# A change to a kernel

A Trainium2 kernel in raw Bass. Each change is traced through the code before it is run; then its result is given, and at the end why.

## The inputs

The reference program's inputs, by name, type and shape:

~~~text
r_x: float32 [1024, 2048]
ids: int32 [1024, 4]
tbl_0: float32 [10000, 4]
tbl_1: float32 [10000, 4]
tbl_2: float32 [100000, 4]
tbl_3: float32 [1000, 4]
W_top1: float32 [2560, 512]
b_top1: float32 [512]
W_top2: float32 [512, 256]
b_top2: float32 [256]
W_top3: float32 [256, 1]
L0_rec_er_W1: float32 [2048, 2048]
L0_rec_er_b1: float32 [2048]
L0_rec_er_g1: float32 [2048]
L0_rec_er_be1: float32 [2048]
L0_rec_er_W2: float32 [2048, 2048]
L0_rec_er_b2: float32 [2048]
L0_rec_ei_W1: float32 [2048, 2048]
L0_rec_ei_b1: float32 [2048]
L0_rec_ei_g1: float32 [2048]
L0_rec_ei_be1: float32 [2048]
L0_rec_ei_W2: float32 [2048, 2048]
L0_rec_ei_b2: float32 [2048]
L0_rec_Wq_r: float32 [512, 512]
L0_rec_bq_r: float32 [512]
L0_rec_Wq_i: float32 [512, 512]
L0_rec_bq_i: float32 [512]
L0_rec_Wk_r: float32 [512, 512]
L0_rec_bk_r: float32 [512]
L0_rec_Wk_i: float32 [512, 512]
L0_rec_bk_i: float32 [512]
L0_rec_Wv_r: float32 [512, 512]
L0_rec_bv_r: float32 [512]
L0_rec_Wv_i: float32 [512, 512]
L0_rec_bv_i: float32 [512]
L0_rec_Wo_r: float32 [512, 512]
L0_rec_bo_r: float32 [512]
L0_rec_Wo_i: float32 [512, 512]
L0_rec_bo_i: float32 [512]
L0_rec_int_Wr: float32 [4, 512, 512]
L0_rec_int_Wi: float32 [4, 512, 512]
L0_rec_meas_Mr: float32 [512, 512]
L0_rec_meas_Mi: float32 [512, 512]
L0_rec_post_W: float32 [512, 512]
L0_rec_post_b: float32 [512]
L0_rec_post_g: float32 [512]
L0_rec_post_be: float32 [512]
~~~

## The kernel

This version passes the check below. Parts that the changes do not touch are left out, as marked.

~~~python
import concourse.bass as bass
from concourse import mybir
from contextlib import ExitStack
F32 = mybir.dt.float32
F32R = mybir.dt.float32r
I32 = mybir.dt.int32
ACT = mybir.ActivationFunctionType
ALU = mybir.AluOpType
AX = mybir.AxisListType
P = 128
B = 1024
HALVES = 2
HB = B // HALVES
BT = HB // P
# ... lines 15 to 19 left out
D = 512
KD = D // P
N = 4
H = 8
HD = D // H
OC = N * D // P
UNIT = 1024
EPS = 1e-5
U_ENC1 = HC * KX * 512 // UNIT
U_TOP = KX // 2 * 512 // UNIT
U_ENC2 = OC * KH * P // UNIT
U_PASS = U_ENC1 + U_TOP + U_ENC2
U_X = KX * HB // UNIT
# ... lines 33 to 39 left out
C_QKVO = 2 * C_ENC
C_TOP1 = C_QKVO + 8 * KD
C_TOP2 = C_TOP1 + KD
C_W3 = C_TOP2 + 2
C_POST = C_W3 + 2
C_ALL = C_POST + 2 * KD
T = B // P
SUB = P // 32
CH = T * KD
Q_R, Q_I, K_R, K_I, V_R, V_I, O_R, O_I = range(8)
SOFT_STEPS = 7
ORDER = (Q_R, K_R, K_I, Q_I)
U_A = U_X + HALVES * U_HALF
U_B = U_A + RAW * T
STEPS = 2 * T
W_COLS = D // 2
ST_A = 16 + HALVES * 2 * (OC + 4) // 2 * 16
def build(nc, x_units, w_units, b1, cols, eye, mask_d, ids, tbls, int_w, meas_w, post_w, post_b, topz_w, top2_w,
          s_T, top_part, at_T, y):
    with ExitStack() as ctx:
        def sb(name, shape, dt, where=ctx):
            return where.enter_context(nc.sbuf_tensor(name, shape, dt))
        def sem(name):
            return ctx.enter_context(nc.semaphore(name))
        ps = ctx.enter_context(nc.psum_tensor("ps", [P, 8, 512], F32))
        colt = sb("colt", [P, C_ALL], F32)
# ... lines 66 to 71 stand in the diff
        x_lo = sb("x_lo", [P, KX, HB], F32R, strm)
        enc = ctx.enter_context(ExitStack())
        h = sb("h", [P, BT, HID], F32, enc)
        x_raw = h[:, :, :].rearrange("p t d -> p (t d)").rearrange("p (k b) -> p k b", k=KX)
        hT_hi = sb("hT_hi", [P, KH, HB], F32R, enc)
        hT_lo = sb("hT_lo", [P, KH, HB], F32R, enc)
        w_hi = [sb(f"w_hi{i}", [P, UNIT], F32R, enc) for i in range(SPLIT)]
        w_lo = [sb(f"w_lo{i}", [P, UNIT], F32R, enc) for i in range(SPLIT)]
        gel = [sb(f"gel{i}", [P, HB], F32, enc) for i in range(2)]
        stage = [sb(f"stage{i}", [P, HB], F32, enc) for i in range(2)]
        b1row = [sb(f"b1row{i}", [P, 512], F32, enc) for i in range(2)]
        stats = sb("stats", [P, BT, HC, 6], F32, enc)
        meanvar = sb("meanvar", [P, BT, 2], F32, enc)
        std = sb("std", [P, 3, BT], F32, enc)
        enc.close()
        att = ctx.enter_context(ExitStack())
        s_hi = [sb("s_hi0", [P, 2, KD, 512], F32R, att)]
        s_lo = [sb("s_lo0", [P, 2, KD, 512], F32R, att)]
        probs = sb("probs", [P, T, H * SUB, N], F32, att)
        mask = sb("mask", [P, 32], F32, att)
        sco = ctx.enter_context(ExitStack())
# ... lines 93 to 100 stand in the diff
        red = sb("red", [P, 3, H * SUB], F32, sco)
        sco.close()
        val = ctx.enter_context(ExitStack())
        v_t = [sb(f"v_t{i}", [P, 2, H, 2, HD], F32R, val) for i in range(2)]
        o_hi = sb("o_hi", [P, 2, KD, 512], F32R, val)
        o_lo = sb("o_lo", [P, 2, KD, 512], F32R, val)
        wt = [sb(f"wt{i}", [P, 2, H, P], F32R, val) for i in range(2)]
# ... lines 108 to 116 stand in the diff
        sup = ctx.enter_context(ExitStack())
        prod = [sb(f"prod{i}", [P, N, 2, W_COLS], F32, sup) for i in range(2)]
        z_t = [sb(f"z_t{i}", [P, N, 2, D], F32, sup) for i in range(2)]
        sup_T = sb("sup_T", [P, 2, KD, B], F32, sup)
        int_a = sb("int_a", [P, 2, 2, KD, D], F32, sup)
        st_cur = [sb(f"st_cur{i}", [P, N * N], F32, sup) for i in range(2)]
        postb = sb("postb", [P, D], F32, sup)
        norm = sb("norm", [P, 4, 2], F32, sup)
        stats2 = sb("stats2", [P, T, 6], F32, sup)
        mv2 = sb("mv2", [P, T, 2], F32, sup)
        std2 = sb("std2", [P, 3, T], F32, sup)
        int_b = sb("int_b", [P, 2, 2, KD, D], F32, sup)
        at_t = [sb(f"at_t{i}", [P, 3, KD, P], F32, sup) for i in range(2)]
# ... lines 130 to 133 left out
        sup_t = [sb(f"sup_t{i}", [P, 2, D], F32, sup) for i in range(2)]
        junk = sb("junk", [P, 2, D], F32, sup)
# ... lines 136 to 173 left out
        qk_high = sem("qk_high")
        qk_low = sem("qk_low")
        neg_done = sem("neg_done")
        sc_mm = sem("sc_mm")
        sc_masked = sem("sc_masked")
        sc_sum = sem("sc_sum")
# ... lines 180 to 184 left out
        bv_high = sem("bv_high")
# ... lines 186 to 235 left out
        row_var = sem("row_var")
        row_std = sem("row_std")
        row_rstd = sem("row_rstd")
        row_ln = sem("row_ln")
        row_tr = sem("row_tr")
        z_gelu = sem("z_gelu")
        part_sum = sem("part_sum")
        t1_mm = sem("t1_mm")
        t1_sum = sem("t1_sum")
        t1_relu = sem("t1_relu")
        t2_mm = sem("t2_mm")
        t2_relu = sem("t2_relu")
# ... lines 248 to 253 stand in the diff
            pe.matmul(out, ll, rh, start=start, stop=False)
            pe.matmul(out, lh, rl, start=False, stop=False)
            return pe.matmul(out, lh, rh, start=False, stop=stop)
        def stream_before(half, e):
            return U_X + half * U_HALF + e * U_PASS
        def stream_pos(half, e, u, late=False):
            extra = 0
            if e == 1 and late:
                extra = U_X
            elif e == 1 and isinstance(u, int):
                extra = min(max(u - X_FROM, 0), U_X)
            return stream_before(half, e) + u + extra
        block = ctx.enter_context(nc.Block())
        @block.sync
        def _(sp):
            for slot in range(RAW):
                sp.sem_inc(raw_in[slot], U_X // RAW * 16)
            def load(pos, src, slot):
                sp.wait_ge(split_done, pos - RAW + 1)
                sp.dma_start(raw[slot][:, :], src).then_inc(raw_in[slot], 16)
# ... lines 274 to 300 left out
            sp.dma_start(mask[:, :], mask_d).then_inc(mask_in, 16)
# ... lines 302 to 323 left out
            def load_at(t, n):
                s = n % 2
                if not (isinstance(t, int) and t == 0 and n < 2):
# ... lines 327 to 341 left out
            sp.dma_start(postb[:, :], post_b.to_broadcast((P, D))).then_inc(fin_in["postb"], 16)
# ... lines 343 to 358 left out
        def _(act):
# ... lines 360 to 367 left out
            def landed(pos, slot):
                act.wait_ge(raw_in[slot], (pos - slot) * 4 + 16)
            def high(half, e, u, static, late=False):
# ... lines 371 to 373 left out
                act.activation(w_hi[u_slot(u, static)][:, :], raw[static % RAW][:, :], ACT.Identity).then_inc(hi_done, 1)
            def u_slot(u, static):
                return static % SPLIT
            with act.Fori(0, HALVES) as half:
                for e in range(2):
                    def it(n):
                        return half * (2 * n) + e * n
                    def store_s(oc, n, kd, en=e):
                        act.wait_ge(s_evac, half * (2 * OC) + en * OC + oc + 2)
                        dst = s_T[en, bass.ds(half * BT, BT), :, kd, n, :].rearrange("t p b -> p t b")
                        act.dma_start(dst, stage[kd % 2][:, :].rearrange("p (t b) -> p t b", t=BT)).then_inc(st_out[kd % 2], 16)
                    def first_high(hp, store=False):
                        for par in range(2):
                            for j in range(8):
# ... lines 388 to 390 left out
                                if j == 2:
                                    act.wait_ge(h_evac, it(4 * HC) + hp * 8 + par * 4 + 4)
                                    act.dma_start(b1row[par][:, :],
                                                  b1[e, bass.ds(hp * 1024 + par * 512, 512)].rearrange("(a n) -> a n", a=1).to_broadcast((P, 512))
# ... lines 395 to 413 left out
                    for k in range(KH):
# ... lines 415 to 417 left out
                        act.activation(gel[k % 2][:, :], ps[:, 4 + k % 4, :], ACT.Gelu,
                                       scale=col(e * C_ENC + C_G + k), bias=col(e * C_ENC + C_BE + k)).then_inc(gelu_done, 1)
# ... lines 420 to 427 left out
                    for oc in range(1, 8):
                        for v in range(2):
                            u = u2 + 2 * oc + 2 + v
                            if oc < 7:
# ... lines 432 to 435 left out
                                act.activation(w_hi[u % SPLIT][:, :], raw[st % RAW][:, :], ACT.Identity).then_inc(hi_done, 1)
                                if e and u - u2 >= 8:
                                    xu = u - u2 - 8
                                    landed(pos + 1, (st + 1) % RAW)
                                    act.activation(x_hi[:, 2 * xu:2 * xu + 2, :],
                                                   raw[(st + 1) % RAW][:, :].rearrange("p (k b) -> p k b", k=2),
                                                   ACT.Identity).then_inc(hi_done, 1)
# ... lines 443 to 455 left out
            def high_s(t, slot):
                for e in range(2):
                    for kd in range(KD):
                        u = e * 2 + kd // 2
                        if kd % 2 == 0:
                            act.wait_ge(raw_in[u], t * 16 + (U_A // RAW + 1) * 16)
                            if not (isinstance(t, int) and t < 2):
                                act.wait_ge(qk_mm, t * 16 - 16)
                        src = raw[u][:, kd % 2 * 512:kd % 2 * 512 + 512].rearrange("p (n s b) -> p s n b", n=N, s=SUB)
                        act.activation(s_hi[slot][:, e, kd, :].rearrange("p (s n b) -> p s n b", n=N, s=SUB), src,
                                       ACT.Identity).then_inc(s_high, 1)
            def high_qk(g, c, slot):
# ... lines 468 to 477 stand in the diff
                for c in range(KD):
                    high_qk(t * 4 + c, c, c % 2)
                    if c == 1:
                        high_s(t + 1, 1 - par)
                    if not first and c == 1:
                        act.wait_ge(soft, t * SOFT_STEPS - SOFT_STEPS + 2)
                        act.activation(mag[:, :, :], square[:, :, 0, :], ACT.Sqrt).then_inc(mag_done, 1)
                    if not first and c == 2:
                        act.wait_ge(soft, t * SOFT_STEPS - SOFT_STEPS + 4)
                        act.activation(mag[:, :, :], mag[:, :, :], ACT.Exp, scale=HD ** -0.5).then_inc(exp_done, 1)
            act.wait_ge(tr_done, 4 * KH)
            act.wait_ge(w_used, CREDIT_W + 4 * U_PASS)
# ... lines 490 to 497 left out
            act.activation(bv_hi[:, :, 0], col(C_QKVO + V_R * KD, 2 * KD), ACT.Identity).then_inc(bv_high, 1)
            act.activation(bv_hi[:, :, 1], col(C_QKVO + V_R * KD, 2 * KD), ACT.Identity).then_inc(bv_high, 1)
            def high_vo(u):
                act.wait_ge(qk_mm, 4 * CH)
                act.wait_ge(raw_in[u % RAW], ((U_B + RAW + u) // RAW + 1) * 16)
                act.activation(x_hi[:, 2 * u:2 * u + 2, :], raw[u % RAW][:, :].rearrange("p (k b) -> p k b", k=2),
                               ACT.Identity).then_inc(hi_done, 1)
# ... lines 505 to 509 left out
            act.activation(mag[:, :, :], mag[:, :, :], ACT.Exp, scale=HD ** -0.5).then_inc(exp_done, 1)
            for u in range(4, U_X):
                high_vo(u)
            def high_sv(t, e, kd):
# ... lines 514 to 517 left out
                act.activation(s_hi[0][:, e, kd, :].rearrange("p (s n b) -> p s n b", n=N, s=SUB), src,
                               ACT.Identity).then_inc(s_high, 1)
            def high_v(q, sub):
                for e in range(2):
                    act.wait_ge(v_mm, 2 * q + e + 1)
                    act.activation(v_t[sub % 2][:, 0, :, e, :], ps[:, sub % 2 * 2 + e, :].rearrange("p (h d) -> p h d", h=H),
                                   ACT.Identity).then_inc(v_high, 1)
            def high_o(q, sub):
                act.wait_ge(av_mm, 2 + q + 1)
                b = 4 + sub % 2 * 2
                for e in range(2):
                    for hh in range(2):
                        act.activation(o_hi[HD * hh:HD * hh + HD, e, :, sub * P:sub * P + P],
                                       ps[HD * e:HD * e + HD, b:b + 2, :].rearrange("p k (c z q) -> p (k c) z q", c=2, z=2)[:, :, hh, :],
                                       ACT.Identity).then_inc(o_high, 1)
            def value_tile(t, last=False):
# ... lines 534 to 538 left out
                for j in range(8):
                    act.wait_ge(wo_mm, t * 8 + j + 1)
                    act.wait_ge(at_out[j % 4], t * 32 + j // 4 * 16 + 16)
                    if isinstance(t, int) and t == 0 and j == 0:
                        act.wait_ge(bias_done, 1)
                    act.activation(out_st[j % 4][:, :].rearrange("p (n s b) -> p s n b", n=N, s=SUB),
                                   ps[:, j % 4, :].rearrange("p (s n b) -> p s n b", n=N, s=SUB), ACT.Identity,
                                   bias=bo_t[:, j:j + 1]).then_inc(wo_evac, 1)
# ... lines 547 to 554 left out
            def half(f):
                return slice(f % 2 * W_COLS, f % 2 * W_COLS + W_COLS)
            def squares(f, q, t):
                act.wait_ge(z_evac, t * 8 + 8)
                if not (isinstance(f, int) and f < 2):
# ... lines 560 to 565 left out
            def norm_squares(t, q):
                act.wait_ge(t_step, t * 4 + 4)
                if not (isinstance(t, int) and t == 0):
# ... lines 569 to 573 left out
            def evac_sup(t):
                for e in range(2):
                    act.wait_ge(st_mm, t * 2 + e + 1)
                    act.activation(sup_T[:, e, :, bass.ds(t * P, P)], ps[:, 6 + e, :].rearrange("p (k b) -> p k b", k=KD),
                                   ACT.Identity).then_inc(st_evac, 1)
            def evac_z(t, par, n):
                for e in range(2):
                    act.wait_ge(z_mm, t * 8 + 2 * n + e + 1)
                    if not (isinstance(t, int) and t < 2):
                        act.wait_ge(t_step, t * 4 - 4)
                    act.activation(z_t[par][:, n, e, :], ps[:, n % 2 * 2 + e, :], ACT.Identity).then_inc(z_evac, 1)
            def negate(t, n):
                act.wait_ge(at_in[n % 2], t * 32 + n // 2 * 16 + 16)
                act.activation(at_t[n % 2][:, 2, :, :], at_t[n % 2][:, 1, :, :], ACT.Copy, scale=-1.0).then_inc(neg2, 1)
            def sup_tile(t, par):
                now = isinstance(t, int)
# ... lines 590 to 622 left out
            def measured_squares(hf, c):
# ... lines 624 to 627 left out
                for e in range(2):
                    act.activation(sq[:, c % 2 * 2 + e, :], ps[:, c % 2 * 2 + e, :], ACT.Square).then_inc(me_sq, 1)
# ... lines 630 to 635 left out
            def row_gelu(t):
                act.wait_ge(row_tr, t + 1)
                for k in range(KD):
                    act.activation(z_out[t // BT][:, k, t % BT * P:t % BT * P + P], ps[:, 6 + t % 2, k * P:k * P + P], ACT.Gelu,
                                   bias=col(C_POST + KD + k), scale=col(C_POST + k)).then_inc(z_gelu, 1)
            def relu_1(hf):
                for c in range(KD):
                    act.wait_ge(t1_sum, hf * KD + c + 1)
                    act.activation(h1_T[:, c, :], h1_T[:, c, :], ACT.Relu, bias=col(C_TOP1 + c)).then_inc(t1_relu, 1)
            def relu_2(hf):
                for c in range(2):
                    act.wait_ge(t2_mm, hf * 2 + c + 1)
                    act.activation(h2_T[:, c, :], ps[:, 4 + c, :], ACT.Relu, bias=col(C_TOP2 + c)).then_inc(t2_relu, 1)
            def result(hf):
                act.wait_ge(y_mm, hf + 1)
                act.activation(y_row[:, hf * HB:hf * HB + HB], ps[0:1, 6, :], ACT.Identity).then_inc(y_done, 1)
            act.wait_ge(fin_in["meas"], 16)
            act.wait_ge(z_mm, 8 * T - 4)
            act.activation(meas_neg, meas[:, 1, :, :], ACT.Copy, scale=-1.0).then_inc(neg3, 1)
# ... lines 655 to 699 left out
        def _(pool):
            def low(pos, slot, lo, hi):
                pool.wait_ge(hi_done, pos + 1)
                pool.tensor_tensor(lo, raw[slot][:, :].rearrange("p (k b) -> p k b", k=2) if len(lo.shape) == 3 else raw[slot][:, :],
                                   hi.bitcast(F32), ALU.subtract).then_inc(split_done, 1)
            def low_x(pos, slot, u):
                low(pos, slot, x_lo[:, 2 * u:2 * u + 2, :], x_hi[:, 2 * u:2 * u + 2, :])
# ... lines 707 to 723 left out
            def low_s(t, slot):
                for e in range(2):
                    for kd in range(KD):
# ... lines 727 to 729 left out
                        low = pool.tensor_tensor(s_lo[slot][:, e, kd, :].rearrange("p (s n b) -> p s n b", n=N, s=SUB), src,
                                                 s_hi[slot][:, e, kd, :].bitcast(F32).rearrange("p (s n b) -> p s n b", n=N, s=SUB),
                                                 ALU.subtract)
# ... lines 733 to 742 left out
            def wide(q, t, sub):
                pool.wait_ge(av_mm, q + 1)
                for z, u, done in ((0, u_hi[:, :, :, :].bitcast(F32), wt_high), (1, u_lo[:, :, :, :], wt_done)):
                    src = u[:, t, sub, :] if isinstance(t, int) else u[:, bass.ds(t, 1), sub, :].rearrange("p o x -> p (o x)")
                    pool.tensor_tensor(wt[sub % 2][:, z, :, :].rearrange("p h (n b) -> p (h n) b", n=N),
                                       src.unsqueeze(2).to_broadcast((P, H * N, 32)),
                                       mask[:, :].unsqueeze(1).to_broadcast((P, H * N, 32)), ALU.mult).then_inc(done, 1)
            def low_sv(t):
                for e in range(2):
                    for kd in range(KD):
# ... lines 753 to 755 left out
                        low = pool.tensor_tensor(s_lo[0][:, e, kd, :].rearrange("p (s n b) -> p s n b", n=N, s=SUB), src,
                                                 s_hi[0][:, e, kd, :].bitcast(F32).rearrange("p (s n b) -> p s n b", n=N, s=SUB),
                                                 ALU.subtract)
# ... lines 759 to 773 left out
            def half(f):
                return slice(f % 2 * W_COLS, f % 2 * W_COLS + W_COLS)
            def phasors(f, q):
                pool.wait_ge(rc_done, f + 1)
                z = z_t[q // 2 % 2][:, :, :, half(q)]
                for e in range(2):
                    last = pool.tensor_tensor(prod[q % 2][:, :, e, :], z[:, :, e, :], mag2[q % 2][:, :, :], ALU.mult)
                last.then_inc(u_done, 1)
            def weighted(f, q):
                pool.wait_ge(g_step, f * 12 + 12)
                z = z_t[q // 2 % 2][:, :, :, half(q)]
                for e in range(2):
                    last = pool.tensor_tensor(prod[q % 2][:, :, e, :], z[:, :, e, :], gsum[:, :, :], ALU.mult)
# ... lines 787 to 789 left out
                pool.tensor_tensor(prod[q % 2][:, 0:2, :, :].rearrange(flat), prod[q % 2][:, 0:2, :, :].rearrange(flat),
                                   prod[q % 2][:, 2:4, :, :].rearrange(flat), ALU.add).then_inc(pairs, 1)
            def cosines(f, q):
                pool.wait_ge(a_step, f * 16 + 16)
                flat = "p n e d -> p (n e d)"
                pool.tensor_tensor(acc[:, :, :, :].rearrange(flat), acc[:, :, :, :].rearrange(flat),
                                   prod[q % 2][:, :, :, :].rearrange(flat), ALU.mult).then_inc(ua_done, 1)
                pool.wait_ge(ua_done, f + 1)
                if not (isinstance(f, int) and f == 0):
                    pool.wait_ge(zg_done, f)
                pool.tensor_tensor(gsum[:, :, :], acc[:, :, 0, :], acc[:, :, 1, :], ALU.add).then_inc(g_done, 1)
# ... lines 801 to 815 left out
            for hf in range(HALVES):
                pool.wait_ge(fin_in[f"part{hf}"], 32)
                pool.tensor_tensor(part[hf][:, :, 0, :], part[hf][:, :, 0, :], part[hf][:, :, 1, :], ALU.add).then_inc(part_sum, 1)
        @block.vector
        def _(dve):
            def split_hidden(dve, it, k):
# ... lines 822 to 824 left out
                dve.tensor_tensor(hT_lo[:, k, :], gel[k % 2][:, :], hT_hi[:, k, :].bitcast(F32), ALU.subtract).then_inc(hT_done, 1)
            dve.sem_inc(h_evac, CREDIT_H)
            dve.sem_inc(s_evac, 1)
            for u in range(U_X):
                x = slice(2 * u, 2 * u + 2)
# ... lines 830 to 832 left out
                dve.tensor_tensor(x_lo[:, x, :], x_raw[:, x, :], x_hi[:, x, :].bitcast(F32), ALU.subtract).then_inc(x_split, 1)
            dve.wait_ge(consts_in, 32)
            with dve.Fori(0, HALVES) as half:
                for e in range(2):
                    def it(n):
                        return half * (2 * n) + e * n
                    for hc in range(HC):
                        dve.wait_ge(w_used, it(U_PASS) + CREDIT_W + 8 * hc + 8)
                        dve.wait_ge(b1_in[hc % 2], it(HC // 2 * 16) + (hc // 2 + 1) * 16)
                        for bt in range(BT):
                            dve.tensor_tensor(h[:, bt, hc * 512:hc * 512 + 512], ps[:, (hc % 2) * 4 + bt, :],
                                              b1row[hc % 2][:, :], ALU.add).then_inc(h_evac, 1)
# ... lines 845 to 852 left out
                    dve.tensor_tensor(std[:, 0, :], meanvar[:, :, 1], std[:, 0, :], ALU.add).then_inc(var_done, 1)
# ... lines 854 to 856 left out
                    for bt in range(BT):
                        dve.tensor_scalar(h[:, bt, :], h[:, bt, :], meanvar[:, bt, 0:1], std[:, 2, bt:bt + 1],
                                          ALU.subtract, ALU.mult).then_inc(ln_done, 1)
# ... lines 860 to 862 left out
                    for c in range(4):
                        dve.wait_ge(st_out[c % 2], it(160) + (c // 2) * 16 + 16)
                        dve.tensor_copy(stage[c % 2][:, :], ps[:, c, :]).then_inc(top_evac, 1)
                        if c == 1:
                            for k in range(2, 6):
                                split_hidden(dve, it, k)
                    for k in range(6, KH):
                        split_hidden(dve, it, k)
                    for oc in range(OC):
                        dve.wait_ge(w_used, it(U_PASS) + CREDIT_W + U_ENC1 + U_TOP + 2 * oc + 2)
                        dve.wait_ge(st_out[oc % 2], it(160) + (oc // 2 + 3) * 16)
                        dve.tensor_scalar(stage[oc % 2][:, :], ps[:, oc % 4, :], col(e * C_ENC + C_B2 + oc), None,
                                          ALU.add).then_inc(s_evac, 1)
            dve.sem_inc(qk_low, 4)
            dve.sem_inc(sc_masked, 4)
            for i in range(2):
                dve.wait_ge(st_out[i], ST_A)
            dve.wait_ge(mask_in, 16)
# ... lines 881 to 904 stand in the diff
                                         in1=square[:, :, 1, :], op0=ALU.add, op1=ALU.add).then_inc(soft, 1)
            def softmax_b(t):
                base = t * SOFT_STEPS
                dve.wait_ge(mag_done, t + 1)
                dve.tensor_reduce(red[:, 0, :], mag[:, :, :], AX.X, ALU.max).then_inc(soft, 1)
                dve.wait_ge(soft, base + 3)
                dve.tensor_tensor(mag[:, :, :], mag[:, :, :], red[:, 0, :].unsqueeze(2).to_broadcast((P, H * SUB, N)),
                                  ALU.subtract).then_inc(soft, 1)
            def softmax_c(t):
                base = t * SOFT_STEPS
                dve.wait_ge(exp_done, t + 1)
                dve.tensor_reduce(red[:, 1, :], mag[:, :, :], AX.X, ALU.add).then_inc(soft, 1)
# ... lines 917 to 919 left out
                dst = probs[:, t, :, :] if isinstance(t, int) else probs[:, bass.ds(t, 1), :, :].rearrange("p o i m -> p (o i) m")
                dve.tensor_tensor(dst, mag[:, :, :], red[:, 2, :].unsqueeze(2).to_broadcast((P, H * SUB, N)),
                                  ALU.mult).then_inc(soft, 1)
# ... lines 923 to 941 left out
            for z in range(2):
                dve.tensor_tensor(bv_lo[:, :, z], col(C_QKVO + V_R * KD, 2 * KD), bv_hi[:, :, z].bitcast(F32),
                                  ALU.subtract).then_inc(bv_low, 1)
# ... lines 945 to 955 left out
            dve.tensor_tensor(u_lo[:, :, :, :], u_lo[:, :, :, :], u_hi[:, :, :, :].bitcast(F32), ALU.subtract).then_inc(u_moved, 1)
            def low_v(q, sub):
                for e in range(2):
                    dve.wait_ge(v_high, 2 * q + e + 1)
                    dve.tensor_tensor(v_t[sub % 2][:, 1, :, e, :], ps[:, sub % 2 * 2 + e, :].rearrange("p (h d) -> p h d", h=H),
                                      v_t[sub % 2][:, 0, :, e, :].bitcast(F32), ALU.subtract).then_inc(v_low, 1)
            def low_o(q, sub):
                b = 4 + sub % 2 * 2
                for e in range(2):
                    for hh in range(2):
                        rows = slice(HD * hh, HD * hh + HD)
                        dve.wait_ge(o_high, 4 * q + 2 * e + 2)
                        dve.tensor_tensor(o_lo[rows, e, :, sub * P:sub * P + P],
                                          ps[HD * e:HD * e + HD, b:b + 2, :].rearrange("p k (c z q) -> p (k c) z q", c=2, z=2)[:, :, hh, :],
                                          o_hi[rows, e, :, sub * P:sub * P + P].bitcast(F32), ALU.subtract).then_inc(o_low, 1)
# ... lines 971 to 978 left out
            dve.tensor_tensor(bo_t[:, :], ps[:, 4, 0:16].rearrange("p (j z) -> p j z", z=2)[:, :, 0],
                              col(C_QKVO + O_R * KD, 2 * KD), ALU.add).then_inc(bias_done, 1)
            with dve.Fori(1, T) as t:
                value_tile(t)
            def magnitudes(f, q):
                s = q % 2
                dve.wait_ge(sq_done, f + 1)
                dve.tensor_tensor(mag2[s][:, :, :], prod[s][:, :, 0, :], prod[s][:, :, 1, :], ALU.add).then_inc(m_step, 1)
# ... lines 987 to 989 left out
                dve.tensor_tensor(mag2[s][:, :, :], mag2[s][:, :, :], zero[s][:, :, :], ALU.add).then_inc(m_step, 1)
# ... lines 991 to 994 left out
            def strengths(t, par):
                dve.wait_ge(emb_in, 16 * N * T)
                if not (isinstance(t, int) and t < 2):
# ... lines 998 to 1000 left out
            def sums(f, q):
                par, s = q // 2 % 2, q % 2
                dve.wait_ge(u_done, f + 1)
                if not (isinstance(f, int) and f == 0):
                    dve.wait_ge(g_done, f)
                dve.wait_ge(cur, (f - s) // 2 + 1 if isinstance(f, int) else tile_of[0] + 1)
                for i in range(N):
                    for j in range(N):
# ... lines 1009 to 1011 left out
                        if i == 0:
                            dve.tensor_scalar(a, u, st, None, ALU.mult).then_inc(a_step, 1)
                        else:
                            dve.wait_ge(a_step, f * 16 + 4 * (i - 1) + j + 1)
                            dve.scalar_tensor_tensor(out=a, in0=u, scalar=st, in1=a, op0=ALU.mult, op1=ALU.add).then_inc(a_step, 1)
            def vanished(f, q):
                par, s = q // 2 % 2, q % 2
                dve.wait_ge(g_done, f + 1)
                for d in range(1, N):
                    for j in range(N):
# ... lines 1022 to 1024 left out
                        dve.scalar_tensor_tensor(out=gsum[:, j, :], in0=zero[s][:, i, :], scalar=st_cur[par][:, i * N + j:i * N + j + 1],
                                                 in1=gsum[:, j, :], op0=ALU.mult, op1=ALU.add).then_inc(g_step, 1)
            def total(f, q):
                par, s = q // 2 % 2, q % 2
                cols_ = slice(s * W_COLS, s * W_COLS + W_COLS)
                dve.wait_ge(pairs, f + 1)
                if not (isinstance(f, int) and f < 4):
                    dve.wait_ge(st_mm, tile_of[1] * 2 - 2)
                dve.tensor_tensor(sup_t[par][:, :, cols_], prod[s][:, 0, :, :], prod[s][:, 1, :, :], ALU.add).then_inc(t_step, 2)
            def norm_eps(t, par):
                dve.wait_ge(nrm_sq, t + 1)
                dve.tensor_scalar(norm[:, 1, par:par + 1], norm[:, 0, par:par + 1], 1e-8, None, ALU.add).then_inc(nrm_a, 1)
            def norm_rows(t, par):
# ... lines 1038 to 1040 left out
                dve.tensor_scalar(sup_t[par][:, :, :], sup_t[par][:, :, :], norm[:, 3, par:par + 1], None, ALU.mult).then_inc(nrm_b, 1)
            tile_of = [0, 0]
            def amplitude_sum(hf, c):
                dve.wait_ge(me_sq, (hf * KD + c + 1) * 2)
                dve.tensor_tensor(amp_T[:, hf, c, :], sq[:, c % 2 * 2, :], sq[:, c % 2 * 2 + 1, :], ALU.add).then_inc(me_sum, 1)
            def row_stats(t):
# ... lines 1047 to 1051 left out
                dve.tensor_tensor(row_t[t % BT], ps[:, 4 + t % 2, :], postb[:, :], ALU.add).then_inc(row_in, 1)
# ... lines 1053 to 1057 left out
                dve.tensor_scalar(std2[:, 0, t:t + 1], mv2[:, t, 1:2], EPS, None, ALU.add).then_inc(row_var, 1)
            def row_norm(t):
# ... lines 1060 to 1062 left out
                dve.tensor_scalar(row_t[t % BT], row_t[t % BT], mv2[:, t, 0:1], std2[:, 2, t:t + 1],
                                  ALU.subtract, ALU.mult).then_inc(row_ln, 1)
            def top_sum(hf):
                dve.wait_ge(part_sum, hf + 1)
                for c in range(KD):
                    dve.wait_ge(t1_mm, hf * KD + c + 1)
                    dve.tensor_tensor(h1_T[:, c, :], ps[:, 4 + c, :], part[hf][:, c, 0, :], ALU.add).then_inc(t1_sum, 1)
# ... lines 1070 to 1127 left out
        def _(pe):
            pe.sem_inc(w_used, CREDIT_W)
            with pe.Fori(0, HALVES) as half:
                for e in range(2):
                    def it(n):
                        return half * (2 * n) + e * n
                    def unit(u, s):
                        pe.wait_ge(split_done, stream_pos(half, e, u, not isinstance(u, int) and late[0]) + 1)
                        return w_hi[s], w_lo[s]
                    late = [False]
                    with pe.Fori(0, HC // 2) as hp:
                        for par in range(2):
# ... lines 1140 to 1142 left out
                            for j in range(8):
# ... lines 1144 to 1146 left out
                                for kk in range(2):
                                    k = 2 * j + kk
                                    for bt in range(BT):
                                        b = slice(bt * P, bt * P + P)
                                        w = slice(kk * 512, kk * 512 + 512)
                                        last = mm3(pe, ps[:, par * 4 + bt, :], x_hi[:, k, b], x_lo[:, k, b],
                                                   wh[:, w], wl[:, w], k == 0, k == KX - 1)
                                last.then_inc(w_used, 1)
                    def turn(k):
                        if k >= 4:
                            pe.wait_ge(gelu_done, it(KH) + k - 3)
                        for bt in range(BT):
                            last = pe.transpose(ps[:, 4 + k % 4, bt * P:bt * P + P], h[:, bt, k * P:k * P + P], ident[:, :])
                        last.then_inc(tr_done, 1)
                    pe.wait_ge(h_evac, it(4 * HC) + CREDIT_H + 12)
                    for j in range(U_TOP):
# ... lines 1163 to 1168 left out
                        for kk in range(2):
                            k = e * 8 + 2 * j + kk
                            for c in range(4):
                                w = slice(kk * 512 + c * P, kk * 512 + c * P + P)
                                last = mm3(pe, ps[:, c, :], wh[:, w], wl[:, w], x_hi[:, k, :], x_lo[:, k, :],
                                           2 * j + kk == 0, 2 * j + kk == 7)
                        last.then_inc(w_used, 1)
                    def second(oc, q, first=False):
                        for v in range(2):
                            wh, wl = unit(U_ENC1 + U_TOP + 2 * oc + v, v)
                            for kk in range(8):
# ... lines 1180 to 1182 left out
                                w = slice(kk * P, kk * P + P)
                                last = mm3(pe, ps[:, q, :], wh[:, w], wl[:, w], hT_hi[:, k, :], hT_lo[:, k, :],
# ... lines 1185 to 1200 left out
            pe.sem_inc(sc_mm, 8)
            def project(g, t, c, par):
                for a, m in enumerate(ORDER):
                    pe.wait_ge(qk_low, 4 * g + a + 1)
                    if isinstance(g, int) and g == 0:
                        pe.wait_ge(s_evac, 1 + 4 * OC)
                    e = m % 2
                    for kd in range(KD):
                        if c == 0 and kd % 2 == 0:
                            pe.wait_ge(split_done, 4 * t + U_A + 2 * e + kd // 2 + 1)
                        w = slice(c * P, c * P + P)
                        last = mm3(pe, ps[:, a, :], x_hi[:, 4 * m + kd, w], x_lo[:, 4 * m + kd, w],
                                   s_hi[par][:, e, kd, :], s_lo[par][:, e, kd, :], kd == 0, kd == KD - 1)
                    last.then_inc(qk_mm, 1)
            def scores(g, slot):
# ... lines 1216 to 1232 stand in the diff
                for c in range(KD):
                    project(t * 4 + c, t, c, par)
                    if not (first and c == 0):
                        scores(t * 4 + c - 1, (c - 1) % 2)
            score_tile(0, 0, first=True)
            with pe.Fori(0, 3) as i:
                score_tile(2 * i + 1, 1)
                score_tile(2 * i + 2, 0)
            score_tile(7, 1)
            scores(CH - 1, 1)
            pe.sem_inc(av_mm, 2)
            def values(t, sub):
                first = isinstance(t, int)
                q = t * 4 + sub
                for e in range(2):
# ... lines 1248 to 1250 left out
                    elif first:
                        pe.wait_ge(qk_low, 4 + 4 * CH)
                    else:
                        pe.wait_ge(wo_evac, t * 8 + b - 3)
                    for kd in range(KD):
# ... lines 1256 to 1260 left out
                        x = slice(sub * P, sub * P + P)
                        last = mm3(pe, ps[:, b, :], s_hi[0][:, e, kd, x], s_lo[0][:, e, kd, x],
                                   x_hi[:, 4 * e + kd, :], x_lo[:, 4 * e + kd, :], kd == 0, kd == KD - 1)
                    last.then_inc(v_mm, 1)
            def attend(t, sub):
                first = isinstance(t, int)
                q = t * 4 + sub
                if first and sub < 2:
                    pe.wait_ge(sc_masked, 4 + 4 * CH)
# ... lines 1270 to 1275 left out
                for hd in range(H):
                    v = [v_t[sub % 2][:, z, hd, :, :].rearrange("p e d -> p (e d)") for z in range(2)]
                    w = [wt[sub % 2][:, z, hd, :] for z in range(2)]
                    last = mm3(pe, ps[:, 4 + sub % 2 * 2 + hd // 4, hd % 4 * P:hd % 4 * P + P], v[0], v[1], w[0], w[1], True, True)
                last.then_inc(av_mm, 1)
            def output(t, j, x):
                e, c = j // 4, j % 4
                w = slice(c * P, c * P + P)
                for kd in range(KD):
                    k = 8 + 4 * e + kd
                    last = mm3(pe, ps[:, c, x], x_hi[:, k, w], x_lo[:, k, w], o_hi[:, e, kd, x], o_lo[:, e, kd, x],
                               kd == 0, kd == KD - 1)
                return last
            def outputs(t):
                pe.wait_ge(o_low, t * 16 + 8)
                for j in range(4):
                    output(t, j, slice(0, 256))
                for j in range(8):
# ... lines 1294 to 1297 left out
                    output(t, j, slice(256, 512) if j < 4 else slice(0, 512)).then_inc(wo_mm, 1)
            def value_tile(t):
# ... lines 1300 to 1304 left out
                if isinstance(t, int):
# ... lines 1306 to 1308 left out
                    for j in range(8):
                        e, w = j // 4, slice(j % 4 * P, j % 4 * P + P)
                        for kd in range(KD):
                            k = 8 + 4 * e + kd
                            last = mm3(pe, ps[:, 4, 2 * j:2 * j + 2], x_hi[:, k, w], x_lo[:, k, w],
                                       bv_hi[:, 4 * e + kd, :], bv_lo[:, 4 * e + kd, :], kd == 0, kd == KD - 1)
# ... lines 1315 to 1319 left out
            def interfere(t, n):
                first = isinstance(t, int) and t == 0
# ... lines 1322 to 1325 left out
                for e in range(2):
# ... lines 1327 to 1332 left out
                    for part in range(2):
                        src = part if e else 2 * part
                        for k in range(KD):
                            last = pe.matmul(ps[:, b, :], a[:, src, k, :], w[:, part ^ e, k, :],
                                             start=(part == 0 and k == 0), stop=(part == 1 and k == KD - 1))
                    last.then_inc(z_mm, 1)
            def turn_sup(t, par):
                pe.wait_ge(nrm_b, t * 2 + 2)
                if not (isinstance(t, int) and t == 0):
# ... lines 1342 to 1344 left out
                for e in range(2):
                    for k in range(KD):
                        last = pe.transpose(ps[:, 6 + e, k * P:k * P + P], sup_t[par][:, e, k * P:k * P + P], ident[:, :])
                    last.then_inc(st_mm, 1)
            def sup_tile(t, par):
                for n in range(N):
                    interfere(t, n)
                if not isinstance(t, int) or t >= 2:
# ... lines 1353 to 1360 left out
            def measure(hf, c):
# ... lines 1362 to 1369 left out
                for e in range(2):
                    for src in range(2):
                        w = meas_neg if src and not e else meas[:, src ^ e, :, :]
                        for k in range(KD):
                            last = pe.matmul(ps[:, c % 2 * 2 + e, :], w[:, k, c * P:c * P + P], sup_T[:, src, k, hf * HB:hf * HB + HB],
                                             start=(src == 0 and k == 0), stop=(src == 1 and k == KD - 1))
                last.then_inc(me_mm, 1)
            def post(t):
# ... lines 1378 to 1384 left out
                for k in range(KD):
                    last = pe.matmul(ps[:, b, :], amp_T[:, hf, k, t % BT * P:t % BT * P + P], post_wt[:, k, :],
                                     start=(k == 0), stop=(k == KD - 1))
                last.then_inc(row_mm, 1)
            def turn_row(t):
# ... lines 1390 to 1396 left out
                for k in range(KD):
                    last = pe.transpose(ps[:, 6 + t % 2, k * P:k * P + P], row_t[t % BT][:, k * P:k * P + P], ident[:, :])
                last.then_inc(row_tr, 1)
            def top_1(hf):
                pe.wait_ge(fin_in["topz"], 16)
                pe.wait_ge(z_gelu, (hf + 1) * BT * KD)
                for c in range(KD):
                    for k in range(KD):
                        last = pe.matmul(ps[:, 4 + c, :], topz[:, k, c * P:c * P + P], z_out[hf][:, k, :],
                                         start=(k == 0), stop=(k == KD - 1))
                    last.then_inc(t1_mm, 1)
            def top_2(hf):
                pe.wait_ge(fin_in["top2"], 16)
                pe.wait_ge(t1_relu, (hf + 1) * KD)
                for c in range(2):
                    for k in range(KD):
                        last = pe.matmul(ps[:, 4 + c, :], top2_wt[:, k, c * P:c * P + P], h1_T[:, k, :],
                                         start=(k == 0), stop=(k == KD - 1))
                    last.then_inc(t2_mm, 1)
            def top_3(hf):
                pe.wait_ge(t2_relu, (hf + 1) * 2)
                for k in range(2):
                    last = pe.matmul(ps[0:1, 6, :], col(C_W3 + k), h2_T[:, k, :], start=(k == 0), stop=(k == 1))
# ... lines 1420 to 1434 left out
            measure(1, 1)
            turn_row(2)
            turn_row(3)
            measure(1, 2)
            top_1(0)
            measure(1, 3)
            top_2(0)
            top_3(0)
            for t in range(BT, T):
                post(t)
            for t in range(BT, T):
                turn_row(t)
# ... lines 1447 to 1452 stand in the diff
    import numpy as np
    return np.concatenate([chunks(wr.T), chunks(wi.T)], 1)
def lay_out(i, np):
    x = i["r_x"]
    xu = np.empty((4, U_X, P, UNIT), x.dtype)
# ... lines 1458 to 1464 stand in the diff
        w1, w2 = i[f"L0_rec_{n}_W1"], i[f"L0_rec_{n}_W2"]
        wu[e, :U_ENC1] = w1.T.reshape(KX // 2, 2, P, HC, 512).transpose(3, 0, 2, 1, 4).reshape(U_ENC1, P, UNIT)
        wu[e, U_ENC1:U_ENC1 + U_TOP] = top[e]
        wu[e, U_ENC1 + U_TOP:] = w2.T.reshape(2, 8, P, OC, P).transpose(3, 0, 2, 1, 4).reshape(U_ENC2, P, UNIT)
    b1 = np.stack([i["L0_rec_er_b1"], i["L0_rec_ei_b1"]])
    c = []
    for n in ("er", "ei"):
# ... lines 1472 to 1478 stand in the diff
    eye = np.eye(P, dtype=np.float32)
    return {"x_units": xu, "w_units": wu, "b1": b1, "cols": cols, "eye": eye, "mask_d": np.tile(np.eye(32, dtype=np.float32), (4, 1)),
            "ids": np.ascontiguousarray(i["ids"].reshape(T, P, N).transpose(1, 0, 2).reshape(P, T * N)),
            "int_w": np.stack([pair(i["L0_rec_int_Wr"][n], i["L0_rec_int_Wi"][n]) for n in range(N)]),
            "meas_w": pair(i["L0_rec_meas_Mr"], i["L0_rec_meas_Mi"]),
            "post_w": chunks(i["L0_rec_post_W"].T), "post_b": i["L0_rec_post_b"].reshape(1, D),
            "topz_w": chunks(i["W_top1"][:D]), "top2_w": chunks(i["W_top2"])}
def kernel(**inputs):
    import numpy as np
    import concourse.bacc as bacc
    from concourse.bass_utils import run_bass_kernel_spmd
    nc = bacc.Bacc("TRN2", target_bir_lowering=False, num_devices=1)
    inputs = {k: np.asarray(v) for k, v in inputs.items()}
# ... lines 1492 to 1494 left out
    aps = {name[3:]: nc.dram_tensor(name, a.shape, mybir.dt.from_np(a.dtype), kind="ExternalInput").ap() for name, a in arrays.items()}
    tbls = [aps.pop(f"tbl_{n}") for n in range(N)]
    s_T = nc.dram_tensor("s_T", (2, T, P, KD, N, P), F32).ap()
# ... lines 1498 to 1502 left out
    return r.results[0]["out_y"].reshape(B, 1)
~~~

## The check

Each version is built for the chip and then run in the instruction-level simulator with its race detector on. The run must end, and the outputs must be finite and agree with the reference within bounds. A version can fail by a data race, a semaphore race, a deadlock, NaN or inf, wrong values, a read of memory that it has not written, or a refusal by the build. The simulator fills memory that was never written with NaN and refuses most reads of bytes that still belong to an earlier tile. The race detector takes semaphore waits and drains, with what follows from them, as order. Queue order serves between TensorE's matmuls and transposes, except in the row-tile case below; on another engine it does not order a compute instruction's write after an earlier compute instruction's read, whatever the distance. It also counts as data races, when nothing orders them, two engines on one PSUM bank and 32-partition quadrant, reads included; two matmuls from different row tiles of one tiling mode into one bank and quadrant; and two Pool instructions in which different Q7 cores both read or both write the same 16 partitions, the cores being counted from each operand's start partition. A wait on an engine's compute instruction covers its earlier compute instructions. Most reads of SBUF or PSUM bytes last written under another tensor's name are refused, padding included.

## Change 1, to the kernel above

~~~diff
--- before.py
+++ after.py
@@ -66,6 +66,9 @@
         ident = sb("ident", [P, P], F32)
         ids_t = sb("ids_t", [P, T * N], I32)
         strength = sb("strength", [P, T, N * N], F32)
+        bv_hi = sb("bv_hi", [P, 2 * KD, 2], F32R)
+        bv_lo = sb("bv_lo", [P, 2 * KD, 2], F32R)
+        bo_t = sb("bo_t", [P, 2 * KD], F32)
         strm = ctx.enter_context(ExitStack())
         raw = [sb(f"raw{i}", [P, UNIT], F32, strm) for i in range(RAW)]
         x_hi = sb("x_hi", [P, KX, HB], F32R, strm)
@@ -93,8 +96,8 @@
         s_hi.append(sb("s_hi1", [P, 2, KD, 512], F32R, sco))
         s_lo.append(sb("s_lo1", [P, 2, KD, 512], F32R, sco))
         q_t = [sb(f"q_t{i}", [P, 2, 2, 512], F32R, sco) for i in range(2)]
-        k_t = [sb(f"k_t{i}", [P, 2, 3, 512], F32R, sco) for i in range(2)]
-        masked = sb("masked", [P, 4, 512], F32, sco)
+        k_t = [sb(f"k_t{i}", [P, 2, 2, 2, 512], F32R, sco) for i in range(2)]
+        masked = sb("masked", [P, 2, 512], F32, sco)
         score = [sb(f"score{i}", [P, H * SUB, 2, N], F32, sco) for i in range(2)]
         square = sb("square", [P, H * SUB, 2, N], F32, sco)
         mag = sb("mag", [P, H * SUB, N], F32, sco)
@@ -108,9 +111,6 @@
         u_hi = sb("u_hi", [P, T, SUB, H * N], F32R, val)
         u_lo = sb("u_lo", [P, T, SUB, H * N], F32, val)
         out_st = [sb(f"out_st{i}", [P, 512], F32, val) for i in range(4)]
-        bv_hi = sb("bv_hi", [P, 2 * KD, 2], F32R, val)
-        bv_lo = sb("bv_lo", [P, 2 * KD, 2], F32R, val)
-        bo_t = sb("bo_t", [P, 2 * KD], F32, val)
         val.close()
         att.close()
         strm.close()
@@ -248,6 +248,10 @@
         y_mm = sem("y_mm")
         y_done = sem("y_done")
         y_out = sem("y_out")
+        def head_parts(m, slot):
+            for half in range(2):
+                hh = half ^ (m % 2)
+                yield (q_t[slot][:, :, hh, :] if m in (Q_R, Q_I) else k_t[slot][:, :, hh, 0, :]), slice(HD * half, HD * half + HD)
         def col(base, n=1):
             return colt[:, base:base + n]
         def mm3(pe, out, lh, ll, rh, rl, start, stop):
@@ -468,10 +472,13 @@
                 act.wait_ge(sc_mm, 4 * g + 4)
                 for a, m in enumerate(ORDER):
                     act.wait_ge(qk_mm, 4 * g + a + 1)
-                    dst = q_t[slot][:, 0, int(m == Q_I), :] if m in (Q_R, Q_I) else k_t[slot][:, 0, int(m == K_R), :]
-                    act.activation(dst, ps[:, a, :], ACT.Identity, bias=col(C_QKVO + m * KD + c)).then_inc(qk_high, 1)
+                    for x, rows in head_parts(m, slot):
+                        last = act.activation(x[rows, 0], ps[rows, a, :], ACT.Identity, bias=col(C_QKVO + m * KD + c)[rows])
+                    last.then_inc(qk_high, 1)
                 act.wait_ge(qk_low, 4 * g + 4 + 3)
-                act.activation(k_t[slot][:, :, 2, :], k_t[slot][:, :, 0, :].bitcast(F32), ACT.Copy, scale=-1.0).then_inc(neg_done, 1)
+                k = k_t[slot]
+                act.activation(k[0:HD, :, :, 1, :], k[HD:P, :, :, 0, :].bitcast(F32), ACT.Copy, scale=-1.0)
+                act.activation(k[HD:P, :, :, 1, :], k[0:HD, :, :, 0, :].bitcast(F32), ACT.Copy).then_inc(neg_done, 1)
             def score_tile(t, first=False, last=False):
                 par = t[1]
                 t = t[0]
@@ -881,24 +888,25 @@
             def low_qk(g, c, slot):
                 for a, m in enumerate(ORDER):
                     dve.wait_ge(qk_high, 4 * g + a + 1)
-                    r = int(m == Q_I) if m in (Q_R, Q_I) else int(m == K_R)
-                    x = q_t[slot] if m in (Q_R, Q_I) else k_t[slot]
-                    dve.scalar_tensor_tensor(out=x[:, 1, r, :], in0=ps[:, a, :], scalar=col(C_QKVO + m * KD + c),
-                                             in1=x[:, 0, r, :].bitcast(F32), op0=ALU.add, op1=ALU.subtract).then_inc(qk_low, 1)
+                    for x, rows in head_parts(m, slot):
+                        last = dve.scalar_tensor_tensor(out=x[rows, 1], in0=ps[rows, a, :], scalar=col(C_QKVO + m * KD + c)[rows],
+                                                        in1=x[rows, 0].bitcast(F32), op0=ALU.add, op1=ALU.subtract)
+                    last.then_inc(qk_low, 1)
             def own_scores(g, c, slot):
-                if not (isinstance(g, int) and g == 0):
-                    dve.wait_ge(sc_sum, g)
-                for b in range(4):
-                    dve.wait_ge(sc_mm, 8 + 4 * g + b + 1)
-                    dve.tensor_tensor(masked[:, b, :].rearrange("p (g r) -> p g r", r=32),
-                                      ps[:, 4 + b, :].rearrange("p (g r) -> p g r", r=32),
-                                      mask[:, :].unsqueeze(1).to_broadcast((P, 16, 32)), ALU.mult).then_inc(sc_masked, 1)
-                dve.wait_ge(sc_masked, 4 + 4 * g + 4)
-                dve.tensor_reduce(score[slot][:, c * 8:c * 8 + 8, :, :].rearrange("p i a m -> p (i a m)"),
-                                  masked[:, :, :].rearrange("p b (g r) -> p (b g) r", r=32), AX.X, ALU.add).then_inc(sc_sum, 1)
+                for p in range(2):
+                    if p or not (isinstance(g, int) and g == 0):
+                        dve.wait_ge(sc_sum, 2 * g + p)
+                    for b in range(2):
+                        dve.wait_ge(sc_mm, 8 + 4 * g + 2 * p + b + 1)
+                        dve.tensor_tensor(masked[:, b, :].rearrange("p (g r) -> p g r", r=32),
+                                          ps[:, 4 + 2 * p + b, :].rearrange("p (g r) -> p g r", r=32),
+                                          mask[:, :].unsqueeze(1).to_broadcast((P, 16, 32)), ALU.mult).then_inc(sc_masked, 1)
+                    dve.wait_ge(sc_masked, 4 + 4 * g + 2 * p + 2)
+                    dve.tensor_reduce(score[slot][:, c * 8 + 4 * p:c * 8 + 4 * p + 4, :, :].rearrange("p i a m -> p (i a m)"),
+                                      masked[:, :, :].rearrange("p b (g r) -> p (b g) r", r=32), AX.X, ALU.add).then_inc(sc_sum, 1)
             def softmax_a(t, slot):
                 base = t * SOFT_STEPS
-                dve.wait_ge(sc_sum, t * 4 + 4)
+                dve.wait_ge(sc_sum, t * 8 + 8)
                 dve.tensor_tensor(square[:, :, :, :], score[slot][:, :, :, :], score[slot][:, :, :, :], ALU.mult).then_inc(soft, 1)
                 dve.wait_ge(soft, base + 1)
                 dve.scalar_tensor_tensor(out=square[:, :, 0, :], in0=square[:, :, 0, :], scalar=1e-8,
@@ -1216,17 +1224,14 @@
                 pe.wait_ge(qk_low, 4 + 4 * g + 4)
                 pe.wait_ge(neg_done, g + 1)
                 for hh in range(2):
-                    rows = slice(HD * hh, HD * hh + HD)
                     for sub in range(SUB):
                         idx = hh * SUB + sub
                         out = ps[:, 4 + idx // 2, (idx % 2) * 256:(idx % 2) * 256 + 256]
                         if idx % 2 == 0:
                             pe.wait_ge(sc_masked, 4 * g + idx // 2 + 1)
-                        for r, k0 in ((0, 1), (1, 0)):
-                            q = [q_t[slot][rows, z, r, :][:, sub * P:sub * P + P] for z in range(2)]
-                            k = [k_t[slot][rows, z, k0:k0 + 2, sub * P:sub * P + P]
-                                 for z in range(2)]
-                            last = mm3(pe, out, q[0], q[1], k[0], k[1], r == 0, r == 1)
+                        q = [q_t[slot][:, z, hh, sub * P:sub * P + P] for z in range(2)]
+                        k = [k_t[slot][:, z, hh, :, sub * P:sub * P + P] for z in range(2)]
+                        last = mm3(pe, out, q[0], q[1], k[0], k[1], True, True)
                         if idx % 2 == 1:
                             last.then_inc(sc_mm, 1)
             def score_tile(t, par, first=False):
@@ -1447,6 +1452,8 @@
             top_1(1)
             top_2(1)
             top_3(1)
+def swap_heads(w):
+    return w.reshape(KD, 2, HD, -1)[:, ::-1].reshape(w.shape)
 def chunks(w):
     return w.reshape(-1, P, w.shape[1]).transpose(1, 0, 2).reshape(P, -1)
 def pair(wr, wi):
@@ -1458,7 +1465,10 @@
     for hf in range(2):
         xu[hf] = x[hf * HB:(hf + 1) * HB].T.reshape(U_X, 2, P, HB).transpose(0, 2, 1, 3).reshape(U_X, P, UNIT)
     for m, n in enumerate(("Wq_r", "Wq_i", "Wk_r", "Wk_i", "Wv_r", "Wv_i", "Wo_r", "Wo_i")):
-        xu[2 + m // 4, 2 * (m % 4):2 * (m % 4) + 2] = i["L0_rec_" + n].T.reshape(2, 2, P, D).transpose(0, 2, 1, 3).reshape(2, P, UNIT)
+        w = i["L0_rec_" + n]
+        if m in (Q_I, K_I):
+            w = swap_heads(w)
+        xu[2 + m // 4, 2 * (m % 4):2 * (m % 4) + 2] = w.T.reshape(2, 2, P, D).transpose(0, 2, 1, 3).reshape(2, P, UNIT)
     wu = np.empty((2, U_PASS, P, UNIT), x.dtype)
     top = i["W_top1"][D:].reshape(2, U_TOP, 2, P, 512).transpose(0, 1, 3, 2, 4).reshape(2, U_TOP, P, UNIT)
     for e, n in enumerate(("er", "ei")):
@@ -1472,7 +1482,7 @@
         for v in ("g1", "be1", "b2"):
             c.append(i[f"L0_rec_{n}_{v}"].reshape(-1, P).T)
     for n in ("bq_r", "bq_i", "bk_r", "bk_i", "bv_r", "bv_i", "bo_r", "bo_i"):
-        c.append(i["L0_rec_" + n].reshape(-1, P).T)
+        c.append((swap_heads(i["L0_rec_" + n]) if n in ("bq_i", "bk_i") else i["L0_rec_" + n]).reshape(-1, P).T)
     c += [i["b_top1"].reshape(-1, P).T, i["b_top2"].reshape(-1, P).T, i["W_top3"].reshape(-1, P).T]
     c += [i["L0_rec_post_g"].reshape(-1, P).T, i["L0_rec_post_be"].reshape(-1, P).T]
     cols = np.ascontiguousarray(np.concatenate(c, 1))
~~~

### Trace

1. Hunks in order.
- `bv_hi`, `bv_lo`, `bo_t` move from `val` to the outermost scope.
- `k_t` goes from `[P, 2, 3, 512]` to `[P, 2, 2, 2, 512]`; `masked` goes from four banks to two.
- `head_parts` is a new generator that maps a projection to (tensor view, partition rows).
- `high_qk` (ACT) writes each projection as two 64-partition halves, and the negation becomes two cross-partition copies.
- `low_qk` (DVE) is split into the same halves.
- `own_scores` works in two pairs of banks, so `sc_sum` rises by 2 per g; `softmax_a` waits for `t * 8 + 8`.
- `scores` (PE) contracts over 128 rows in one group per (hh, sub).
- On the host, `swap_heads` is applied to `Wq_i`, `Wk_i` and their biases.

2. Space. Loop bounds give KX=16, KH=16, HC=4, OC=16, T=8, and `raw_in` arithmetic gives RAW=4.
- Outer: colt 576 (if C_ENC is 48), ident 512, ids_t 128, strength 512, moved tensors 64+64+32. Sum 1,888.
- strm: 16,384 + 32,768 + 32,768 = 81,920.
- att: 32,768 + 4,096 + 128 = 36,992.
- sco: s_hi1/s_lo1 32,768, q_t 16,384, k_t 2·16,384, masked 4,096, score 2,048, square 1,024, mag 512, red 384. Sum 89,984.

The attention phase totals 210,784 bytes. The encoder phase, with SPLIT=2 since `second` uses slots 0 and 1, is 1,888 + 81,920 + 127,440 = 211,248. The SBUF page of the Trainium skill gives about 208 KiB usable, that is 212,992. Both fit, with about 1,600 bytes left at the tightest. The sup phase has lines left out, but grows only by 160 bytes.

3. Overlays. Offsets from the base shared by `sco` and `val`: k_t[0] is now 49,152–65,536, k_t[1] 65,536–81,920, masked 81,920–86,016, score from 86,016. In `val`, wt is 49,152–65,536, u_hi/u_lo 65,536–73,728, out_st 73,728–81,920. Could a `val` write hit k_t while PE still reads it? u comes after the last softmax on DVE. That softmax needs `sc_sum` 64, and DVE reached it through `sc_mm` 8+4·31+4 = 136, the end of scores(31). out_st is written only after `wo_mm`. At the old place, bv_hi (from 81,920) would now lie on `masked`; at the outer scope it shares bytes with nothing. ACT writes it whole, z=0 and z=1, before its use.

4. Which rows go where? For even m, half 0 goes to hh 0 and half 1 to hh 1. For odd m (Q_I=1, K_I=3), hh is flipped. The host swap puts head 2c+1 of the imaginary projections in rows 0–63 and head 2c in rows 64–127.
- q hh 0: rows 0–63 Qr of head 2c, rows 64–127 Qi of head 2c.
- q hh 1: rows 0–63 Qi of head 2c+1, rows 64–127 Qr of head 2c+1.
- k part 0: the same arrangement.

All of k's z, hh, part 0 rows are written; part 1 gets both row halves from the two Copy instructions. No byte is left unwritten.

5. Does the algebra hold? Part 1 has rows 0–63 = −(lower half) and rows 64–127 = +(upper half).
- hh 0: part 0 gives QrKr+QiKi; part 1 gives −QrKi+QiKr. These are the old two columns.
- hh 1: part 0 gives QiKi+QrKr; part 1 gives −QiKr+QrKi, the opposite sign.

Is the sign visible? The only reader shown is `softmax_a`, which squares `score[slot]` by itself and adds the two squares. The sign vanishes.

6. Host shapes. `w.reshape(4, 2, 64, -1)[:, ::-1]` swaps output rows in pairs before `.T`; a bias becomes (4,2,64,1) and returns to (512,). Both use the same swap, and `col(C_QKVO + m * KD + c)[rows]` takes the bias on the rows of the data.

7. Legality. ACT copying SBUF partitions 64–127 to 0–63 is an input start different from the output start; `high_o` also has that form from PSUM. The output is `[64, 2, 2, 512]`, three free dims. In `low_qk` in0, in1, scalar and output all start at the same partition (0 or 64), so the VectorE page's two-quadrant hang does not arise; only in0 is PSUM.

8. Does the negation read finished data? ACT waits for `qk_low, 4 * g + 4 + 3`. The semaphore starts at 4, so this means three lows of g: Q_R, K_R, K_I. Each increment hangs on the second half, and a wait covers the earlier half. The highs were seen by DVE through `qk_high`, so they are ordered too. The two copies read part 0 and write part 1, so neither touches the other's bytes. For g=0 the value is 7; for g=31 it is 131.

9. Slot reuse. ACT waits `sc_mm, 4 * g + 4`. With 8 given in advance, g=2 waits for 12, the end of scores(0), which itself waited for all lows and for `neg_done` 1. So the writes of slot 0 follow the reads by PE, by DVE and by ACT's own copies. `neg_done` sits on the second copy and covers the first. DVE's lows follow through `qk_high`.

10. PSUM banks 0–3. Bank a is read by ACT twice, then by DVE after `qk_high`, then rewritten by PE after `qk_low, 4 * g + a + 1`. For g=1, a=0 that is 5, the first low of g=0, raised on its second half. No two engines meet there.

11. Banks 4–7. Each (hh, sub) is one three-matmul group, start on the first; the bank's other half is finished before or begins later, so clearing bits harms nothing. Rows are now all 128, so no row tiles differ. The wait `sc_masked, 4 * g + idx // 2 + 1` still names the bank's previous masking.

12. `own_scores` by hand.
- g=0: p=0 needs `sc_mm` 9 and 10, then `sc_masked` 6, reduce, `sc_sum` 1. p=1 waits for `sc_sum` 1, `sc_mm` 11 and 12, `sc_masked` 8, `sc_sum` 2.
- g=1: p=0 waits for 2.
- g=31: p=0 waits for 62, p=1 for 63, final 64, with `sc_masked` 132 = 4+4·32 as `attend` wants.

The reduce reads 2·512 = 32 groups of 32 and writes 4·2·4 = 32 scores at `c*8+4p`. `masked` is rewritten only after the reduce that read it. `softmax_a` for t=7 waits for 64. A further wait on `sc_sum` in lines left out cannot be judged.

13. Weighing. The riskiest new access is the second half-partition copy, which reads k rows 0–63 and writes rows 64–127; `act.wait_ge(qk_low, 4 * g + 4 + 3)` closes its reads and `act.wait_ge(sc_mm, 4 * g + 4)` its writes. Space has a small but positive margin. No fault was found on the printed lines, so the version is expected to pass; the residual risk is in unseen lines and in the tight SBUF total.

Verdict before the run: it passes the check (chance of passing: 86 in 100).

### Result

The version passed the check.

## Why change 1 passed

A near version failed with a data race:

~~~text
RaceCondition: Single-core race (core 0)
WRITE(bv_hi) without proper synchronization with prior op WRITE(masked) which is DVE instruction #882, but this WRITE is only synchronized with DVE instructions through #879.
Prior Instruction I-5859 : DVE TensorTensor wait:S[sc_mm]>=129 out=[dt.float32@masked_set:[[1024, 128], [1, 512]]] in=[dt.float32@ps_set+2048:[[4096, 128], [1, 512]], dt.float32@mask_set:[[32, 128], [0, 16], [1, 32]]] op=AluOpType.mult  update:S[sc_masked]++1
Current Instruction I-2778 : ACT Activation out=[dt.float32r@bv_hi_set:[[16, 128], [2, 8]]] in=[dt.float32@colt_set+112:[[144, 128], [1, 8]], 0, 1, 0] func=ActivationFunctionType.Identity  update:S[bv_high]++1
~~~

From that version to this one:

~~~diff
--- before.py
+++ after.py
@@ -67,4 +67,7 @@
         ids_t = sb("ids_t", [P, T * N], I32)
         strength = sb("strength", [P, T, N * N], F32)
+        bv_hi = sb("bv_hi", [P, 2 * KD, 2], F32R)
+        bv_lo = sb("bv_lo", [P, 2 * KD, 2], F32R)
+        bo_t = sb("bo_t", [P, 2 * KD], F32)
         strm = ctx.enter_context(ExitStack())
         raw = [sb(f"raw{i}", [P, UNIT], F32, strm) for i in range(RAW)]
@@ -109,7 +112,4 @@
         u_lo = sb("u_lo", [P, T, SUB, H * N], F32, val)
         out_st = [sb(f"out_st{i}", [P, 512], F32, val) for i in range(4)]
-        bv_hi = sb("bv_hi", [P, 2 * KD, 2], F32R, val)
-        bv_lo = sb("bv_lo", [P, 2 * KD, 2], F32R, val)
-        bo_t = sb("bo_t", [P, 2 * KD], F32, val)
         val.close()
         att.close()
~~~

The easiest place to break was the overlay of `val` on `sco`. By the printed shapes, `k_t` grows from 24,576 to 32,768 bytes. `masked` therefore starts at 81,920 bytes from the shared base, where `bv_hi` stood in `val`. In the kernel before the change that offset held `score[0]`; likely ACT's wait `act.wait_ge(soft, t * SOFT_STEPS - SOFT_STEPS + 4)` covered it, though the call that picks the slot is left out.

The near version kept `bv_hi` in `val`. Its message names the pair: ACT's write of `bv_hi` against the DVE write of `masked` that waits for `sc_mm` 129, which is g=30, first bank. ACT was ordered only through #879. That fits the wait `act.wait_ge(qk_low, 4 * g + 4 + 3)` at g=31: it ends at the K_I halves, with two Q_I halves next and the masking as #882.

The deciding rule is the check's: without a wait, nothing orders one engine's write after another engine's write to the same bytes. The outer-scope lines for `bv_hi`, `bv_lo` and `bo_t` give those tensors bytes that no phase shares. The cost is 160 bytes, and the largest sum among the phases whose tensors are all printed is 211,248 of about 212,992.

On a chip. No chip run of this version is shown, and a pass in the simulator leaves that open.

The trace in hindsight. The forecast was right. Step 3 decided it: it computed that `bv_hi` "would now lie on `masked`" at 81,920 and that the outer scope shares bytes with nothing, which is the pair the near run reports. The message's row length of 144 for `colt_set` confirms the 576 bytes that step 2 left conditional, and the pass settles that the total fits. Step 3's order of `u` after the last softmax rested on left-out lines, and it did not discuss `wt` on `k_t[0]`; the pass settles both for the simulator. Step 13 named the half-partition copy as riskiest, while the near version broke at the overlay of step 3.

To carry over. When a tensor in one scope grows, recompute the offsets of the scope that reuses its bytes, and for each tensor that now covers another name find the wait that orders its first write after the old tensor's last access.
